# A change to a kernel

A Trainium2 kernel in raw Bass. Each change is traced through the code before it is run; then its result is given, and at the end why.

## The inputs

From the reference program:

~~~python
kernel_name = 'mk_metaformer_d1_conv_nhwc512_r4_15d77f'
_drawn_inputs = setup_inputs
def setup_inputs(seed: int=0):
    np.random.seed(seed)
    _w = jnp.asarray
    def _rec_inputs():
        import jax
        import jax.numpy as jnp
        _gk = jax.random.key(seed)
        x = -0.000125 + 0.9999 * jax.random.normal(jax.random.fold_in(_gk, 1), (16, 16, 16, 128), jnp.float32)
        return x
    x = _rec_inputs()
    def _L0_conv_setup():
        import jax, jax.numpy as jnp
        import numpy as np
        GROUPS = 8
        STRIDES = (1, 1)
        DILATION = (1, 1)
        key = jax.random.key(seed)
        k1, k2, k3 = jax.random.split(key, 3)
        inputs = jax.random.normal(k1, (16, 16, 16, 128), dtype=jnp.float32)
        kernel = jax.random.normal(k2, (3, 3, 128 // GROUPS, 128), dtype=jnp.float32) * 0.05
        bias = jax.random.normal(k3, (128,), dtype=jnp.float32) * 0.05
        return {'inputs': inputs, 'kernel': kernel, 'bias': bias}
    _L0_conv_all = _L0_conv_setup()
    _L0_conv_in = {k: v for k, v in _L0_conv_all.items() if k in ('kernel', 'bias')}
    del _L0_conv_all
    def _L0_ffn_setup():
        import jax, jax.numpy as jnp
        import numpy as np
        B, S, D, H, E, K = (2, 512, 128, 256, 8, 2)
        def _moe(x, router_w, w_gate, w_up, w_down):
            bsz, seq, d = x.shape
            flat = x.reshape(-1, d)
            logits = flat @ router_w.T
            topk_vals, topk_idx = jax.lax.top_k(logits, K)
            topk_w = jax.nn.softmax(topk_vals, axis=-1)
            s = flat.shape[0]
            dense_w = jnp.zeros((s, E), dtype=flat.dtype).at[jnp.arange(s)[:, None], topk_idx].add(topk_w)
            g = jnp.einsum('sd,edh->esh', flat, w_gate)
            u = jnp.einsum('sd,edh->esh', flat, w_up)
            y = jnp.einsum('esh,ehd->esd', jax.nn.silu(g) * u, w_down)
            out = jnp.einsum('esd,se->sd', y, dense_w)
            return out.reshape(bsz, seq, d)
        key = jax.random.key(seed)
        k1, k2, k3, k4, k5 = jax.random.split(key, 5)
        return {'x': jax.random.normal(k1, (B, S, D), dtype=jnp.float32), 'router_w': jax.random.normal(k2, (E, D), dtype=jnp.float32) * D ** (-0.5), 'w_gate': jax.random.normal(k3, (E, D, H), dtype=jnp.float32) * D ** (-0.5), 'w_up': jax.random.normal(k4, (E, D, H), dtype=jnp.float32) * D ** (-0.5), 'w_down': jax.random.normal(k5, (E, H, D), dtype=jnp.float32) * H ** (-0.5)}
    _L0_ffn_all = _L0_ffn_setup()
    _L0_ffn_in = {k: v for k, v in _L0_ffn_all.items() if k in ('router_w', 'w_gate', 'w_up', 'w_down')}
    del _L0_ffn_all
    return {'x': x, 'L0_conv_kernel': _L0_conv_in['kernel'], 'L0_conv_bias': _L0_conv_in['bias'], 'L0_ffn_router_w': _L0_ffn_in['router_w'], 'L0_ffn_w_gate': _L0_ffn_in['w_gate'], 'L0_ffn_w_up': _L0_ffn_in['w_up'], 'L0_ffn_w_down': _L0_ffn_in['w_down']}
def setup_inputs(seed=0):
    import zlib
    import numpy as np
    out = dict(_drawn_inputs(seed))
    spreads = {}
    factors = {}
    for name, (base, spread) in spreads.items():
        noise = np.random.default_rng([zlib.crc32(name.encode()), seed]).standard_normal(out[name].shape)
        drawn = base * np.exp(spread * noise) if base else spread * noise
        out[name] = jnp.asarray(drawn.astype(out[name].dtype))
    for name, factor in factors.items():
        out[name] = (out[name] * factor).astype(out[name].dtype)
    return out
~~~

## The kernel

This version passes the check below. Parts that the changes do not touch are left out, as marked.

~~~python
from contextlib import ExitStack
import numpy as np
import concourse.bass as bass
from concourse import mybir
ALU = mybir.AluOpType
ACT = mybir.ActivationFunctionType
AX = mybir.AxisListType
F32 = mybir.dt.float32
F32R = mybir.dt.float32r
F16 = mybir.dt.float16
U32 = mybir.dt.uint32
I32 = mybir.dt.int32
P = 128
IMG, HH, WW = 2, 16, 16
PAIRS = HH // 2
N = IMG * HH * WW
TT = N // P
CHUNKS = 8
TOK = CHUNKS * N
E = 8
H = 256
GROUPS = 8
GC = P // GROUPS
CH = 2
HC = P // CH
HG = GROUPS // CH
BANDS = 2 * 3
EPS_CONV, EPS_FFN = 1e-6, 1e-5
BATCHES = [(n, n + 1) for n in range(CHUNKS)]
LAST = len(BATCHES) - 1
BATCH_OF = [b for b, (c0, c1) in enumerate(BATCHES) for _ in range(c0, c1)]
PARTS = [(0, 4), (4, 7), (7, 8)]
PIECE = [4, 4, 2]
BT = max(c1 - c0 for c0, c1 in BATCHES) * TT
NT = [(c1 - c0) * TT for c0, c1 in PARTS]
GOFF = [c0 * N for c0, c1 in PARTS]
PIECES = [(g, i, i + PIECE[g]) for g in range(len(PARTS)) for i in range(0, NT[g], PIECE[g])]
FIRST_PIECE = [sum(p[0] < g for p in PIECES) for g in range(len(PARTS) + 1)]
YT0 = [0, 0, NT[1]]
CAP = TOK + P
FULL = -(-(2 * NT[0] * P - E * (P - 1)) // P) // 2 * 2
TILES = [FULL, 2 * CHUNKS * TT + E - 1 - FULL]
SLOTS = [(t + 1) // 2 for t in TILES]
FIRST = [sum(SLOTS[:r]) for r in range(len(TILES))]
UNITS = sum(SLOTS)
ROUND_OF_UNIT = [r for r, c in enumerate(SLOTS) for _ in range(c)]
COUNT = [min(2, TILES[r] - 2 * (u - FIRST[r])) for u, r in enumerate(ROUND_OF_UNIT)]
LAST_UNIT = [(2 * sum(NT[:g + 1]) + E - 2) // 2 for g in range(len(PARTS))]
SEGS = len(PARTS) * E
X_GROUPS = [(0, 1), (1, 2), (2, 4), (4, 6), (6, 8)]
POOL_GROUPS, POOL_BATCHES = 3, 1
EARLY = 4
DVE_PADS = 2
ROW = P + 3
ID, WEIGHT, RSTD = P, P + 1, P + 2
WROW = 2 * 2 * H + 2 * P
RING = 10
YB = 10
NOWHERE = 1 << 20
ADD_UNIT = 31
MAGIC = 1597463007.0
ROUNDER = 12582912.0
NEWTON_STEPS = 10
def metaformer_moe(nc, x_rows, x_cols, conv_k, conv_b, router, gate_up_w, down_w, out):
    zs = nc.dram_tensor("zs", [E * CAP + P, ROW], F32, kind="Internal").ap()
    yb = nc.dram_tensor("yb", [2 * TOK, P], F32, kind="Internal").ap()
    with ExitStack() as ctx:
        def sb(name, shape, dt=F32):
            return ctx.enter_context(nc.sbuf_tensor(name, shape, dt))
        def sem(name):
            return ctx.enter_context(nc.semaphore(name))
        ident = sb("ident", [P, P])
        centre = sb("centre", [P, P])
        ones, upper = sb("ones", [P, P], F16), sb("upper", [P, P], F16)
        expert_id = sb("expert_id", [P, E])
        ecap, estep = sb("ecap", [P, E]), sb("estep", [P, len(PARTS), E])
        tri = sb("tri", [P, SEGS, SEGS])
        tile_id, tile_row = sb("tile_id", [P, 1]), sb("tile_row", [P, 1])
# ... lines 79 to 109 left out
        held_sum = sb("held_sum", [P, E])
        passed = sb("passed", [P, len(BATCHES), E], F16)
        gap, gap_n, th = sb("gap", [P, BT]), sb("gap_n", [P, BT]), sb("th", [P, BT])
        chosen = sb("chosen", [P, 2, BT, E])
        slot_f = sb("slot_f", [P, 2, BT])
        slot = sb("slot", [P, 2, CHUNKS * TT], U32)
        till = sb("till", [P, len(PARTS) + 1, E])
        count, tiles_a = sb("count", [P, len(PARTS), E]), sb("tiles_a", [P, len(PARTS), E])
        full_a, full, upto = sb("full_a", [P, E]), sb("full", [P, E]), sb("upto", [P, E])
        seg_tiles, seg_row = sb("seg_tiles", [P, SEGS]), sb("seg_row", [P, SEGS + 1])
# ... lines 120 to 133 left out
        def bank(name, cols=N):
            return ctx.enter_context(nc.psum_tensor(name, [P, cols], F32))
        ps_z, ps_y0 = bank("ps_z"), bank("ps_y0")
        ps_gu0, ps_gu1 = bank("ps_gu0", 2 * N), bank("ps_gu1", 2 * N)
        ps_h, ps_y1 = bank("ps_h"), bank("ps_y1")
        ps_x = [ps_z[:], ps_y0[:]]
        ps_conv = [ps_gu0[:, 0:N], ps_gu0[:, N:2 * N]]
        ps_t, ps_w = ps_gu1[:, 0:N], [ps_gu1[:, 0:N]] + [ps_gu1[:, N:2 * N]] * (E - 1)
        ps_gu = [ps_gu0[:], ps_gu1[:]]
        ps_y = [ps_y0[:], ps_y1[:]]
        def ps_route(b):
            return (ps_h[:], ps_y1[:])[(b - LAST - 1) % 2]
        def logits_of(b):
            cols = (BATCHES[b][1] - BATCHES[b][0]) * TT * E
            return ps_route(b)[:, 0:cols].rearrange("p (t e) -> p t e", e=E)
        def ranks_of(b):
            cols = (BATCHES[b][1] - BATCHES[b][0]) * TT * E + E
            return ps_route(b)[:, BT * E:BT * E + cols].rearrange("p (t e) -> p t e", e=E)
        def ends_of(b):
            return ranks_of(b)[:, (BATCHES[b][1] - BATCHES[b][0]) * TT, :]
        def table_of(r):
            return ps_route((PARTS[0][1] - 1, LAST)[r])[:, 2 * P:N]
        x_loaded = [sem(f"x_loaded{n}") for n in range(CHUNKS)]
        xc_loaded = [sem(f"xc_loaded{n}") for n in range(CHUNKS)]
        ck_loaded, bias_loaded, rw_loaded = sem("ck_loaded"), sem("bias_loaded"), sem("rw_loaded")
        ew_loaded = [sem(f"ew_loaded{e}") for e in range(E)]
        down_loaded = sem("down_loaded")
        ident_zeroed, ident_ready, centre_ready = sem("ident_zeroed"), sem("ident_ready"), sem("centre_ready")
        pads_zeroed, neghalf_ready, nulls_ready = sem("pads_zeroed"), sem("neghalf_ready"), sem("nulls_ready")
        iod_ready, upper_ready, ids_ready = sem("iod_ready"), sem("upper_ready"), sem("ids_ready")
        own_ready, ckw_ready = sem("own_ready"), sem("ckw_ready")
        rstd1_warm = sem("rstd1_warm")
        rwT_ready, rwc_ready = sem("rwT_ready"), sem("rwc_ready")
        w_ready_ps, w_hi_ready, w_lo_ready = sem("w_ready_ps"), sem("w_hi_ready"), sem("w_lo_ready")
        bn1_ready, mv1_ready, ve1_ready, rstd1_made, rstd1_ready = (
            sem("bn1_ready"), sem("mv1_ready"), sem("ve1_ready"), sem("rstd1_made"), sem("rstd1_ready"))
        xn_ready, xnT_ready = sem("xn_ready"), sem("xnT_ready")
        pad_even, pad_odd = sem("pad_even"), sem("pad_odd")
        conv_ready, relu_ready, t_ready = sem("conv_ready"), sem("relu_ready"), sem("t_ready")
        t_rows_ready, t_copied, logits_ready = sem("t_rows_ready"), sem("t_copied"), sem("logits_ready")
        bn2_ready, mv2_ready, ve2_ready, rstd2_made, newton_step = (
            sem("bn2_ready"), sem("mv2_ready"), sem("ve2_ready"), sem("rstd2_made"), sem("newton_step"))
        sorted_ready, chosen_ready, oh_ready, mask_ready, rank_ready, slot_step, slots_ready = (
            sem("sorted_ready"), sem("chosen_ready"), sem("oh_ready"), sem("mask_ready"), sem("rank_ready"),
            sem("slot_step"), sem("slots_ready"))
        held_summed, passed_ready = sem("held_summed"), sem("passed_ready")
        gap_made, gap_ready, th_ready, w_ready = sem("gap_made"), sem("gap_ready"), sem("th_ready"), sem("w_ready")
        scattered = [sem(f"scattered{n}") for n in range(CHUNKS)]
        counted, tiles_step = sem("counted"), sem("tiles_step")
        table_step, entry_ready, table_ps_ready, table_ready, regions_ready = (
            sem("table_step"), sem("entry_ready"), sem("table_ps_ready"), sem("table_ready"), sem("regions_ready"))
        nulls_stored = sem("nulls_stored")
        zt_loaded = [sem(f"zt_loaded{r}") for r in range(RING)]
        zT_ready, z_hi_ready, z_lo_ready = sem("zT_ready"), sem("z_hi_ready"), sem("z_lo_ready")
        gu_ready, sg_ready, h_ready, hps_ready, hT_ready = (
            sem("gu_ready"), sem("sg_ready"), sem("h_ready"), sem("hps_ready"), sem("hT_ready"))
        yps_ready, y_ready = sem("yps_ready"), sem("y_ready")
        y_stored = [sem(f"y_stored{b}") for b in range(YB)]
        yt_loaded = [sem(f"yt_loaded{i}") for i in range(len(PIECES))]
        first_added, rows_ready, out_stored = sem("first_added"), sem("rows_ready"), sem("out_stored")
        def tiles_of(chunks):
            return slice(chunks[0] * TT, chunks[1] * TT)
        parities = [(slice(0, HC), 0), (slice(HC, P), 1)]
        banded = "p (q j w) -> p q j w"
        block = ctx.enter_context(nc.Block())
        def stored_by(u):
            return sum(16 * COUNT[v] for v in range(u % YB, u + 1, YB))
        def loaded_by(u):
            return sum(16 * COUNT[v] for v in range(u % RING, u + 1, RING))
# ... lines 203 to 208 left out
        def _(sp):
# ... lines 210 to 278 left out
            chunks_landed(PARTS[0])
            sp.wait_ge(table_ready, 1)
            load_round(0, 8)
            pad_regions()
            load_round(8, FIRST[1])
            chunks_landed((PARTS[0][1], CHUNKS))
            sp.wait_ge(nulls_stored, 16 * (E + 1))
            sp.wait_ge(table_ready, 2)
            load_round(FIRST[1], 32)
            gather_rows(0)
# ... lines 289 to 292 left out
            store_rows(2)
            sp.wait_ge(out_stored, 16 * len(PIECES))
        @block.tensor
        def _(pe):
# ... lines 297 to 299 left out
            def transpose_x(n):
                pe.wait_ge(xn_ready, n + 1)
                if n >= 2:
                    pe.wait_ge(pad_even, n - 1)
                    pe.wait_ge(pad_odd, n - 1)
                for q in range(TT):
                    last = nc.tensor.transpose(ps_x[n % 2][:, q * P:(q + 1) * P], xn[n % 2][:, q, :], ident[:])
                last.then_inc(xnT_ready, 1)
            def conv(n, h):
                if h == 0:
                    pe.wait_ge(pad_even, n + 1)
                    pe.wait_ge(pad_odd, n + 1)
                if n >= 1:
                    pe.wait_ge(relu_ready, CH * (n - 1) + h + 1)
                dst = ps_conv[h][:, 0:N // CH].rearrange(banded, q=IMG, j=PAIRS)
                for k in range(BANDS):
                    below, dx = divmod(k, 3)
                    last = nc.tensor.matmul(
                        dst, ckw[:, h * BANDS + k, :],
                        pad[n % 2][:, h * IMG:(h + 1) * IMG, below:below + PAIRS, dx:dx + WW],
                        start=k == 0, stop=k == BANDS - 1)
                last.then_inc(conv_ready, 1)
            def transpose_t(n):
                pe.wait_ge(t_ready, n + 1)
                if n >= 1:
                    pe.wait_ge(t_copied, 2 * n)
                else:
                    pe.wait_ge(w_lo_ready, 1)
                for t in range(TT):
                    last = nc.tensor.transpose(ps_t[:, t * P:(t + 1) * P], xc[:, n, t * P:(t + 1) * P], ident[:])
                last.then_inc(t_rows_ready, 1)
            def logits(n):
                b = BATCH_OF[n]
                if n == BATCHES[b][0] and b >= 2:
                    pe.wait_ge(slots_ready, b - 1)
                    if b - 2 == PARTS[0][1] - 1:
                        pe.wait_ge(table_ready, 1)
                pe.wait_ge(t_ready, n + 1)
                for t in range(TT):
                    last = nc.tensor.matmul(logits_of(b)[:, (n - BATCHES[b][0]) * TT + t, :],
                                            xc[:, n, t * P:(t + 1) * P], rwc[:], start=True, stop=True)
                last.then_inc(logits_ready, 1)
            def centre_weights(e):
                pe.wait_ge(ew_loaded[e], 16)
                if e >= 2:
                    pe.wait_ge(w_lo_ready, e)
                nc.tensor.matmul(ps_w[e], centre[:], ew[:, e], start=True, stop=True).then_inc(w_ready_ps, 1)
            def rank(b):
                held = (BATCHES[b][1] - BATCHES[b][0]) * TT
                pe.wait_ge(mask_ready, b + 1)
                pe.wait_ge(passed_ready, b + 1)
                dst = ranks_of(b)
                nc.tensor.matmul(dst, upper[:], mask[:, BT - held:BT + 1, :], start=True, stop=False)
                nc.tensor.matmul(dst, ones[:], passed[:, b:b + 1, :].broadcast_to([P, held + 1, E]),
                                 start=False, stop=False)
                for t in range(held):
                    last = nc.tensor.matmul(dst[:, t + 1:held + 1, :], ones[:],
                                            mask[:, BT - held + t:BT - held + t + 1, :].broadcast_to([P, held - t, E]),
                                            start=False, stop=t == held - 1)
                last.then_inc(rank_ready, 1)
            def table(r):
                pe.wait_ge(entry_ready, r + 1)
                for c in range(2):
                    last = nc.tensor.matmul(table_of(r)[0:1, c * TILES[r]:(c + 1) * TILES[r]],
                                            entry[0:TILES[r], c:c + 1], ident[0:TILES[r], 0:TILES[r]],
                                            start=True, stop=True)
                last.then_inc(table_ps_ready, 1)
            def experts_of(first, last):
                r = ROUND_OF_UNIT[first]
                i = 2 * (first - FIRST[r])
                held = sum(COUNT[first:last])
                pe.wait_ge(table_ready, r + 1)
                _, at = nc.values_load_multi_w_load_instructions(
                    tab[r][0:1, i:i + held], engines=[mybir.EngineType.PE], min_val=0, max_val=(E - 1) * WROW,
                    skip_runtime_bounds_check_because="the table's experts are clamped to the last one on the chip")
                return {u: at[2 * (u - first):2 * (u - first) + COUNT[u]] for u in range(first, last)}
            def transpose_z(u):
                pe.wait_ge(zt_loaded[u % RING], loaded_by(u))
                if u >= 1:
                    pe.wait_ge(z_hi_ready, u)
                    pe.wait_ge(z_lo_ready, u)
                for s in range(COUNT[u]):
                    last = nc.tensor.transpose(ps_z[:, s * P:(s + 1) * P], zt[:, u % RING, s, 0:P], ident[:])
                last.then_inc(zT_ready, 1)
            def gate_up(u, at):
                pe.wait_ge(z_hi_ready, u + 1)
                pe.wait_ge(z_lo_ready, u + 1)
                if u >= 2:
                    pe.wait_ge(h_ready, u - 1)
                for s in range(COUNT[u]):
                    hi, lo = wall[:, bass.ds(at[s], 2 * H)], wall[:, bass.ds(at[s] + 2 * H, 2 * H)]
                    dst = ps_gu[u % 2][:, s * N:(s + 1) * N]
                    nc.tensor.matmul(dst, z_lo[u % 2][:, s, :], hi, start=True, stop=False)
                    nc.tensor.matmul(dst, z_hi[u % 2][:, s, :], hi, start=False, stop=False)
                    last = nc.tensor.matmul(dst, z_hi[u % 2][:, s, :], lo, start=False, stop=True)
                last.then_inc(gu_ready, 1)
            def transpose_h(u):
                pe.wait_ge(h_ready, u + 1)
                if u == 0:
                    pe.wait_ge(slots_ready, LAST)
                    pe.wait_ge(counted, 2)
                if u >= 1:
                    pe.wait_ge(hT_ready, u)
                for q in range(2 * COUNT[u]):
                    last = nc.tensor.transpose(ps_h[:, q * P:(q + 1) * P],
                                               hh[u % 2][:, q // 2, q % 2 * P:(q % 2 + 1) * P], ident[:])
                last.then_inc(hps_ready, 1)
            def down(u, at):
                pe.wait_ge(hT_ready, u + 1)
                if u == 1:
                    pe.wait_ge(table_ready, 2)
                if u >= 2:
                    pe.wait_ge(y_ready, u - 1)
                for s in range(COUNT[u]):
                    for j in range(2):
                        last = nc.tensor.matmul(ps_y[u % 2][:, s * P:(s + 1) * P], hT[u % 2][:, s, j * P:(j + 1) * P],
                                                wall[:, bass.ds(at[s] + 4 * H + j * P, P)].bitcast(F32),
                                                start=j == 0, stop=j == 1)
                last.then_inc(yps_ready, 1)
            pe.wait_ge(ident_ready, 1)
            keep_warm(10)
            pe.wait_ge(rw_loaded, 16)
            pe.wait_ge(centre_ready, 2)
            nc.tensor.matmul(ps_h[:, 0:E], centre[:], rwT[:], start=True, stop=True).then_inc(rwT_ready, 1)
            keep_warm(6)
            centre_weights(0)
# ... lines 426 to 431 left out
            centre_weights(2)
            pe.wait_ge(rwc_ready, 1)
            logits(0)
            transpose_t(0)
            pe.wait_ge(upper_ready, 4)
            for n in range(1, CHUNKS):
                conv(n, 0)
                if n >= 2:
                    logits(n - 1)
                    transpose_t(n - 1)
                else:
                    rank(0)
                    centre_weights(3)
                if n + 1 < CHUNKS:
                    transpose_x(n + 1)
                conv(n, 1)
                if EARLY + n - 1 < E:
                    centre_weights(EARLY + n - 1)
                if n >= 2:
                    rank(n - 1)
                if n == PARTS[0][1] + 1:
                    table(0)
            at = {}
            pe.wait_ge(pad_even, CHUNKS - 1)
            pe.wait_ge(pad_odd, CHUNKS - 1)
            transpose_z(0)
            logits(CHUNKS - 1)
            transpose_t(CHUNKS - 1)
            pe.wait_ge(relu_ready, CH * CHUNKS)
            pe.wait_ge(w_hi_ready, E)
            pe.wait_ge(w_lo_ready, E)
            pe.wait_ge(down_loaded, 16)
            for u in range(UNITS + 2):
                if u < UNITS and u % 4 == 0:
                    at.update(experts_of(u, min(u + 4, UNITS)))
                if u == 3:
                    table(1)
                if u + 1 < UNITS:
                    transpose_z(u + 1)
                if u == 1:
                    pe.wait_ge(t_copied, 2 * CHUNKS)
                if u < UNITS:
                    gate_up(u, at[u])
                if u == 0:
                    rank(LAST)
                if 1 <= u <= UNITS:
                    transpose_h(u - 1)
                if u >= 2:
                    down(u - 2, at[u - 2])
        @block.scalar
        def _(act):
            def normalise_x(n):
                group = [i for i, (c0, c1) in enumerate(X_GROUPS) if c0 <= n < c1][0]
                act.wait_ge(rstd1_ready, group + 1)
                if n >= 2:
                    act.wait_ge(xnT_ready, n - 1)
                out4 = xn[n % 2][:].rearrange("p (h b) (k c) -> p h b k c", h=CH, k=2)
                for t in range(TT):
                    i = n * TT + t
                    last = nc.scalar.activation(out4[:, :, t // 2, t % 2, :],
                                                xt[:, i, :].rearrange("p (h c) -> p h c", h=CH),
                                                ACT.Identity, bias=nmr1[:, i:i + 1], scale=rstd1[:, i:i + 1])
                last.then_inc(xn_ready, 1)
            def pads(n):
                act.wait_ge(xnT_ready, n + 1)
                if n >= 2:
                    act.wait_ge(conv_ready, CH * (n - 1))
                for rows_of, par in parities[:1 if n < DVE_PADS else 2]:
                    nc.scalar.copy(pad[n % 2][rows_of, :, par:par + PAIRS, 1:1 + WW],
                                   ps_x[n % 2][rows_of, :].rearrange(banded, q=CH * IMG, j=PAIRS)
                                   ).then_inc((pad_even, pad_odd)[par], 1)
            def conv_relu(n, h):
                act.wait_ge(conv_ready, CH * n + h + 1)
                if h == 0 and n >= 2:
                    act.wait_ge(t_ready, n - 1)
                for rows_of, par in parities:
                    last = nc.scalar.activation(
                        relu[n % 2][h * HC:(h + 1) * HC, :].rearrange("p (b k m) -> p b k m", b=IMG, k=2)[:, :, par, :],
                        ps_conv[h][rows_of, 0:N // CH].rearrange("p (b m) -> p b m", b=IMG),
                        ACT.Relu, bias=bias[rows_of, h:h + 1])
                last.then_inc(relu_ready, 1)
            def copy_rows(n):
                act.wait_ge(t_rows_ready, n + 1)
                for k in range(2):
                    nc.scalar.copy(rows[:, k, n * TT:(n + 1) * TT, 0:P], ps_t.rearrange("p (t c) -> p t c", t=TT)
                                   ).then_inc(t_copied, 1)
            def row_scalars(b):
                i, c = tiles_of(BATCHES[b]), (BATCHES[b][1] - BATCHES[b][0]) * TT
                act.wait_ge(gap_ready, b + 1)
                nc.scalar.copy(rows[:, :, i, RSTD], rstd2[:, i].rearrange("p (o t) -> p o t", o=1)
                               .broadcast_to([P, 2, c]))
                if b >= 1:
                    act.wait_ge(w_ready, b)
                nc.scalar.activation(th[:], gap_n[:], ACT.Tanh, scale=0.5).then_inc(th_ready, 1)
                act.wait_ge(th_ready, b + 1)
                nc.scalar.activation(rows[:, 0, i, WEIGHT], th[:, 0:c], ACT.Identity, bias=half[:, 0:1],
                                     scale=half[:, 0:1])
                nc.scalar.activation(rows[:, 1, i, WEIGHT], th[:, 0:c], ACT.Identity, bias=half[:, 0:1],
                                     scale=half[:, 1:2]).then_inc(w_ready, 1)
            def weight_heads(e):
                act.wait_ge(w_ready_ps, e + 1)
                nc.scalar.copy(wall3[:, e, 0:2 * H], ps_w[e]).then_inc(w_hi_ready, 1)
            def z_heads(u):
                c = COUNT[u] * P
                act.wait_ge(zT_ready, u + 1)
                if u >= 2:
                    act.wait_ge(gu_ready, u - 1)
                nc.scalar.copy(z_hi[u % 2][:].rearrange("p s c -> p (s c)")[:, 0:c], ps_z[:, 0:c]
                               ).then_inc(z_hi_ready, 1)
            def silu(u):
                act.wait_ge(gu_ready, u + 1)
                if u >= 2:
                    act.wait_ge(h_ready, u - 1)
                for s in range(COUNT[u]):
                    last = nc.scalar.activation(sg[u % 2][:, s, :], ps_gu[u % 2][:, s * N:s * N + H], ACT.Silu,
                                                scale=zt[:, u % RING, s, RSTD:RSTD + 1])
                last.then_inc(sg_ready, 1)
# ... lines 549 to 567 left out
            act.wait_ge(bias_loaded, 16)
            conv_relu(0, 0)
            conv_relu(0, 1)
            pads(1)
            weight_heads(2)
            copy_rows(0)
            normalise_x(2)
            for n in range(1, CHUNKS):
                conv_relu(n, 0)
                if n >= 2:
                    copy_rows(n - 1)
                else:
                    row_scalars(0)
                if n + 1 < CHUNKS:
                    pads(n + 1)
                if n == 1:
                    weight_heads(3)
                conv_relu(n, 1)
                if n + 2 < CHUNKS:
                    normalise_x(n + 2)
                if EARLY + n - 1 < E:
                    weight_heads(EARLY + n - 1)
                if n >= 2:
                    row_scalars(n - 1)
            z_heads(0)
            copy_rows(CHUNKS - 1)
            for u in range(UNITS + 2):
                if u + 1 < UNITS:
                    z_heads(u + 1)
                if u < UNITS:
                    silu(u)
                if u == 1:
                    row_scalars(LAST)
                if u >= 2:
                    y_rows(u - 2)
            for u in range(UNITS - YB, UNITS):
                act.wait_ge(y_stored[u % YB], stored_by(u))
            for piece in range(FIRST_PIECE[2], FIRST_PIECE[3]):
                for k in range(2):
                    gather_row(act, piece, k)
        @block.vector
        def _(dve):
            def stats_x(n):
# ... lines 611 to 619 left out
            def variance_x(group):
                i = tiles_of(X_GROUPS[group])
                dve.wait_ge(mv1_ready, X_GROUPS[group][1])
                nc.vector.tensor_scalar(ve1[:, i], mv1[:, i, 1], 1.0, EPS_CONV, ALU.mult, ALU.add
                                        ).then_inc(ve1_ready, 1)
            newtons = [0]
            def inverse_root(v, dst):
# ... lines 627 to 632 left out
                for k in range(3):
                    to = dst if k == 2 else r_next
                    dve.wait_ge(newton_step, s + 3 * k + 1)
                    nc.vector.scalar_tensor_tensor(square[:, 0:c], r, -0.5, r, ALU.mult, ALU.mult
# ... lines 637 to 644 left out
            def shift_x(group):
                i = tiles_of(X_GROUPS[group])
                if group < POOL_GROUPS:
                    dve.wait_ge(rstd1_made, group + 1)
                else:
                    dve.wait_ge(ve1_ready, group + 1)
                    inverse_root(ve1[:, i], rstd1[:, i])
                nc.vector.scalar_tensor_tensor(nmr1[:, i], mv1[:, i, 0], -1.0, rstd1[:, i], ALU.mult, ALU.mult
                                               ).then_inc(rstd1_ready, 1)
            def pad_odds(n):
                rows_of, par = parities[1]
                dve.wait_ge(xnT_ready, n + 1)
                nc.vector.tensor_copy(pad[n % 2][rows_of, :, par:par + PAIRS, 1:1 + WW],
                                      ps_x[n % 2][rows_of, :].rearrange(banded, q=CH * IMG, j=PAIRS)
                                      ).then_inc(pad_odd, 1)
            def residual(n):
                dve.wait_ge(relu_ready, CH * (n + 1))
                dve.wait_ge(xc_loaded[n], 16)
                nc.vector.tensor_tensor(xc[:, n, :], relu[n % 2][:], xc[:, n, :], ALU.add).then_inc(t_ready, 1)
            def stats_t(n):
                dve.wait_ge(t_copied, 2 * n + 1)
                if n >= 1:
                    dve.wait_ge(mv2_ready, n)
                for t in range(TT):
                    nc.vector.bn_stats(bn2[:, t, :], xt[:, n * TT + t, :]).then_inc(bn2_ready, 1)
                dve.wait_ge(bn2_ready, (n + 1) * TT)
                for t in range(TT):
                    last = nc.vector.bn_aggr(mv2[:, n * TT + t, :], bn2[:, t, :])
                last.then_inc(mv2_ready, 1)
            def deviation_t(b):
                i = tiles_of(BATCHES[b])
                dve.wait_ge(mv2_ready, BATCHES[b][1])
                nc.vector.tensor_scalar(ve2[:, i], mv2[:, i, 1], 1.0, EPS_FFN, ALU.mult, ALU.add
                                        ).then_inc(ve2_ready, 1)
                if b >= POOL_BATCHES:
                    dve.wait_ge(ve2_ready, b + 1)
                    inverse_root(ve2[:, i], rstd2[:, i])
            def top_two(b):
                c0, c = BATCHES[b][0] * TT, (BATCHES[b][1] - BATCHES[b][0]) * TT
                done = c0 + c
                logits = logits_of(b)
                dve.wait_ge(logits_ready, BATCHES[b][1])
                if b >= 1:
                    dve.wait_ge(gap_made, b)
                    dve.wait_ge(oh_ready, b)
                for t in range(c):
                    nc.vector.max(sorted_l[:, t, :], logits[:, t, :]).then_inc(sorted_ready, 1)
                dve.wait_ge(sorted_ready, done)
                for t in range(c):
                    nc.vector.max_index(sorted_e[:, t, :], sorted_l[:, t, :], logits[:, t, :]
                                        ).then_inc(chosen_ready, 1)
                nc.vector.tensor_tensor(gap[:, 0:c], sorted_l[:, 0:c, 0], sorted_l[:, 0:c, 1], ALU.subtract
                                        ).then_inc(gap_made, 1)
                dve.wait_ge(chosen_ready, done)
                for k in range(2):
                    last = nc.vector.tensor_tensor(
                        oh[:, k, 0:c], expert_id[:].rearrange("p (o e) -> p o e", o=1).broadcast_to([P, c, E]),
                        sorted_e[:, 0:c, k:k + 1].broadcast_to([P, c, E]), ALU.is_equal)
                last.then_inc(oh_ready, 1)
                dve.wait_ge(oh_ready, b + 1)
                if b >= 1:
                    dve.wait_ge(rank_ready, b)
                    dve.wait_ge(held_summed, b)
                nc.vector.tensor_tensor(mask[:, BT - c:BT, :], oh[:, 0, 0:c], oh[:, 1, 0:c], ALU.add
                                        ).then_inc(mask_ready, 1)
            def scale_gap(b):
                c = (BATCHES[b][1] - BATCHES[b][0]) * TT
                dve.wait_ge(gap_made, b + 1)
                if b < POOL_BATCHES:
                    dve.wait_ge(rstd2_made, b + 1)
                if b >= 1:
                    dve.wait_ge(th_ready, b)
                nc.vector.tensor_tensor(gap_n[:, 0:c], gap[:, 0:c], rstd2[:, tiles_of(BATCHES[b])], ALU.mult
                                        ).then_inc(gap_ready, 1)
            def slots(b):
                i, c = tiles_of(BATCHES[b]), (BATCHES[b][1] - BATCHES[b][0]) * TT
                dve.wait_ge(rank_ready, b + 1)
                nc.vector.tensor_tensor(chosen[:, :, 0:c], oh[:, :, 0:c],
                                        ranks_of(b)[:, 0:c, :].rearrange("p (o t) e -> p o t e", o=1)
                                        .broadcast_to([P, 2, c, E]), ALU.mult).then_inc(slot_step, 1)
                dve.wait_ge(slot_step, 2 * b + 1)
                nc.vector.tensor_reduce(slot_f[:, :, 0:c], chosen[:, :, 0:c], AX.X, ALU.add).then_inc(slot_step, 1)
                dve.wait_ge(slot_step, 2 * b + 2)
                nc.vector.tensor_copy(slot[:, :, i], slot_f[:, :, 0:c]).then_inc(slots_ready, 1)
            def pass_on(b):
                c = (BATCHES[b][1] - BATCHES[b][0]) * TT
# ... lines 731 to 735 left out
                nc.vector.tensor_tensor(passed[:, b + 1, :], passed[:, b, :], held_sum[:], ALU.add
                                        ).then_inc(passed_ready, 1)
            def count_tiles(g):
                b = PARTS[g][1] - 1
                dve.wait_ge(rank_ready, b + 1)
                nc.vector.tensor_tensor(count[:, g], ends_of(b), ecap[:], ALU.subtract).then_inc(counted, 1)
                if b == LAST:
                    nc.vector.tensor_copy(base_i[:], ends_of(b)[0:1, :]).then_inc(regions_ready, 1)
                dve.wait_ge(counted, g + 1)
                nc.vector.tensor_scalar(tiles_a[:, g], count[:, g], 1.0 / P, 127.0 / 256, ALU.mult, ALU.add
                                        ).then_inc(tiles_step, 1)
                dve.wait_ge(tiles_step, 2 * g + 1)
                nc.vector.tensor_scalar(till[:, g + 1], tiles_a[:, g], ROUNDER, ROUNDER, ALU.add, ALU.subtract
                                        ).then_inc(tiles_step, 1)
            def first_table():
                dve.wait_ge(counted, 1)
                nc.vector.tensor_scalar(full_a[:], count[:, 0], 1.0 / P, -127.0 / 256, ALU.mult, ALU.add
                                        ).then_inc(table_step, 1)
# ... lines 754 to 764 left out
                dve.wait_ge(table_step, 5)
                nc.vector.tensor_scalar(upto[:], ends[:, 0:E], float(FULL), None, ALU.min).then_inc(table_step, 1)
                nc.vector.tensor_scalar(passed_by[:, 0, 0:E], ends[:, 0:E], tile_id[:], float(WROW),
                                        ALU.is_le, ALU.mult)
                nc.vector.scalar_tensor_tensor(passed_by[:, 1, 0:E], ends[:, 0:E], tile_id[:], skip[:, 0:E],
                                               ALU.is_le, ALU.mult).then_inc(table_step, 1)
                dve.wait_ge(table_step, 7)
                nc.vector.tensor_reduce(entry_s[:], passed_by[:, :, 0:E], AX.X, ALU.add).then_inc(table_step, 1)
                nc.vector.tensor_copy(till[:, 0, 0:1], upto[:, 0:1])
                nc.vector.tensor_tensor(till[:, 0, 1:E], upto[:, 1:E], upto[:, 0:E - 1], ALU.subtract
                                        ).then_inc(table_step, 1)
                dve.wait_ge(table_step, 8)
                nc.vector.tensor_scalar(entry[:, 0:1], entry_s[:, 0:1], float((E - 1) * WROW), None, ALU.min)
                nc.vector.tensor_scalar(entry[:, 1:2], entry_s[:, 1:2], tile_row[:], float(E * CAP),
                                        ALU.add, ALU.min).then_inc(entry_ready, 1)
            def second_table():
                dve.wait_ge(tiles_step, 2 * len(PARTS))
                dve.wait_ge(table_step, 9)
                by_part = "p (g e) -> p g e"
                nc.vector.tensor_tensor(seg_tiles[:].rearrange(by_part, e=E), till[:, 1:], till[:, 0:len(PARTS)],
                                        ALU.subtract).then_inc(table_step, 1)
                nc.vector.scalar_tensor_tensor(
                    seg_row[:, 0:SEGS].rearrange(by_part, e=E), till[:, 0:len(PARTS)], float(P),
                    ecap[:].rearrange("p (o e) -> p o e", o=1).broadcast_to([P, len(PARTS), E]), ALU.mult, ALU.add
                ).then_inc(table_step, 1)
                dve.wait_ge(table_step, 10)
                nc.vector.tensor_tensor(tri_t[:], tri[:],
                                        seg_tiles[:].rearrange("p (o s) -> p o s", o=1).broadcast_to([P, SEGS, SEGS]),
                                        ALU.mult).then_inc(table_step, 1)
                dve.wait_ge(table_step, 11)
                nc.vector.tensor_tensor(seg_gap[:], seg_row[:, 1:], seg_row[:, 0:SEGS], ALU.subtract
                                        ).then_inc(table_step, 1)
                dve.wait_ge(table_step, 13)
                nc.vector.tensor_reduce(ends[:], tri_t[:], AX.X, ALU.add).then_inc(table_step, 1)
                nc.vector.scalar_tensor_tensor(skip[:], seg_tiles[:], -float(P), seg_gap[:], ALU.mult, ALU.add
                                               ).then_inc(table_step, 1)
                dve.wait_ge(table_step, 15)
                nc.vector.scalar_tensor_tensor(passed_by[:, 0], ends[:], tile_id[:],
                                               estep[:].rearrange("p g e -> p (g e)"), ALU.is_le, ALU.mult)
                nc.vector.scalar_tensor_tensor(passed_by[:, 1], ends[:], tile_id[:], skip[:], ALU.is_le, ALU.mult
                                               ).then_inc(table_step, 1)
                dve.wait_ge(table_step, 16)
                nc.vector.tensor_reduce(entry_s[:], passed_by[:], AX.X, ALU.add).then_inc(table_step, 1)
                dve.wait_ge(table_step, 17)
                nc.vector.tensor_scalar(entry_row[:], entry_s[:, 1:2], tile_row[:], seg_row[:, 0:1], ALU.add, ALU.add
                                        ).then_inc(table_step, 1)
                dve.wait_ge(table_ps_ready, 1)
                nc.vector.tensor_scalar(entry[:, 0:1], entry_s[:, 0:1], float((E - 1) * WROW), None, ALU.min)
                dve.wait_ge(table_step, 18)
                nc.vector.tensor_scalar(entry[:, 1:2], entry_row[:], float(E * CAP), None, ALU.min
                                        ).then_inc(entry_ready, 1)
            def table_row(g):
                dve.wait_ge(table_ps_ready, g + 1)
                nc.vector.tensor_copy(tab[g][:], table_of(g)[0:1, 0:2 * TILES[g]]).then_inc(table_ready, 1)
            def weight_tails(e):
                dve.wait_ge(w_hi_ready, e + 1)
                nc.vector.tensor_tensor(wall3[:, e, 2 * H:4 * H], ps_w[e], wall3[:, e, 0:2 * H].bitcast(F32),
                                        ALU.subtract).then_inc(w_lo_ready, 1)
            def z_tails(u):
                c = COUNT[u] * P
                dve.wait_ge(z_hi_ready, u + 1)
                if u >= 2:
                    dve.wait_ge(gu_ready, u - 1)
                nc.vector.tensor_tensor(z_lo[u % 2][:].rearrange("p s c -> p (s c)")[:, 0:c], ps_z[:, 0:c],
                                        z_hi[u % 2][:].rearrange("p s c -> p (s c)")[:, 0:c].bitcast(F32), ALU.subtract
                                        ).then_inc(z_lo_ready, 1)
            def gated(u):
                dve.wait_ge(sg_ready, u + 1)
                if u >= 2:
                    dve.wait_ge(hps_ready, u - 1)
                for s in range(COUNT[u]):
                    last = nc.vector.scalar_tensor_tensor(
                        hh[u % 2][:, s, :], ps_gu[u % 2][:, s * N + H:(s + 1) * N], zt[:, u % RING, s, RSTD:RSTD + 1],
                        sg[u % 2][:, s, :], ALU.mult, ALU.mult)
                last.then_inc(h_ready, 1)
            def h_cols(u):
                c = COUNT[u]
                dve.wait_ge(hps_ready, u + 1)
                if u >= 2:
                    dve.wait_ge(yps_ready, u - 1)
                nc.vector.tensor_copy(hT[u % 2][:, 0:c, :].rearrange("p s c -> p (s c)"), ps_h[:, 0:c * H]
                                      ).then_inc(hT_ready, 1)
            def add_rows(piece):
                g, i0, i1 = PIECES[piece]
                lo = PARTS[g][0] * TT
                sums = xt[:, lo + i0:lo + i1, :]
                dve.wait_ge(yt_loaded[piece], 32)
                nc.vector.tensor_tensor(sums, sums, yt[:, 0, YT0[g] + i0:YT0[g] + i1, :], ALU.add
                                        ).then_inc(first_added, 1)
                dve.wait_ge(first_added, piece + 1)
                nc.vector.tensor_tensor(sums, sums, yt[:, 1, YT0[g] + i0:YT0[g] + i1, :], ALU.add
                                        ).then_inc(rows_ready, 1)
# ... lines 857 to 871 left out
            dve.wait_ge(rwT_ready, 1)
            nc.vector.tensor_copy(rwc[:], ps_h[:, 0:E]).then_inc(rwc_ready, 1)
            shift_x(1)
            stats_x(2)
# ... lines 876 to 880 left out
            residual(0)
            shift_x(2)
            weight_tails(2)
            top_two(0)
            stats_t(0)
            deviation_t(0)
            slots(0)
            scale_gap(0)
            pass_on(0)
            weight_tails(3)
            stats_x(4)
            stats_x(5)
            variance_x(3)
            shift_x(3)
            for n in range(1, CHUNKS):
                residual(n)
                if n >= 2:
                    if n == PARTS[1][1]:
                        count_tiles(1)
                    slots(n - 1)
                    pass_on(n - 1)
                if EARLY + n - 1 < E:
                    weight_tails(EARLY + n - 1)
                if n in (1, 2):
                    stats_x(n + 5)
                if n == 3:
                    variance_x(4)
                    shift_x(4)
                if n == PARTS[0][1]:
                    count_tiles(0)
                    first_table()
                if n == PARTS[0][1] + 1:
                    table_row(0)
                if n == CHUNKS - 1:
                    z_tails(0)
                top_two(n)
                if n < CHUNKS - 1:
                    stats_t(n)
                    deviation_t(n)
                    scale_gap(n)
            for u in range(UNITS + 2):
                if u == 3:
                    table_row(1)
                if u + 1 < UNITS:
                    z_tails(u + 1)
                if u < UNITS:
                    gated(u)
                if u == 0:
                    stats_t(CHUNKS - 1)
                    deviation_t(LAST)
                    scale_gap(LAST)
                if u == 1:
                    slots(LAST)
                if u == 2:
                    count_tiles(2)
                    second_table()
                if 1 <= u <= UNITS:
                    h_cols(u - 1)
                if 0 <= u - ADD_UNIT < FIRST_PIECE[1]:
                    add_rows(u - ADD_UNIT)
            for piece in range(FIRST_PIECE[1], len(PIECES)):
                add_rows(piece)
        @block.gpsimd
        def _(pool):
            last_row = nc.gpsimd.to_reg(E * CAP - 1)
            last_token = nc.gpsimd.to_reg(2 * TOK - 1)
            def rstd_x(group):
                i = tiles_of(X_GROUPS[group])
                pool.wait_ge(ve1_ready, group + 1)
                nc.gpsimd.tensor_tensor(rstd1[:, i], ve1[:, i], neghalf[:, 0:i.stop - i.start], ALU.pow
                                        ).then_inc(rstd1_made, 1)
            def rstd_t(b):
                i = tiles_of(BATCHES[b])
                pool.wait_ge(ve2_ready, b + 1)
                nc.gpsimd.tensor_tensor(rstd2[:, i], ve2[:, i], neghalf[:, 0:i.stop - i.start], ALU.pow
                                        ).then_inc(rstd2_made, 1)
            def dispatch(n):
                b = BATCH_OF[n]
                pool.wait_ge(slots_ready, b + 1)
                pool.wait_ge(w_ready, b + 1)
                pool.wait_ge(t_copied, 2 * (n + 1))
# ... lines 962 to 1020 left out
            nc.gpsimd.memset(estep[:, :, 0:E - 1], float(WROW)).then_inc(iod_ready, 1)
            nc.gpsimd.memset(estep[:, 0:len(PARTS) - 1, E - 1], -float((E - 1) * WROW)).then_inc(iod_ready, 1)
            nc.gpsimd.memset(estep[:, len(PARTS) - 1, E - 1:E], 0.0).then_inc(iod_ready, 1)
            nc.gpsimd.iota(tile_id[:], pattern=[[0, 1]], base=0, channel_multiplier=1,
                           allow_small_or_imprecise_dtypes=True).then_inc(iod_ready, 1)
# ... lines 1026 to 1033 left out
            rstd_t(0)
            pool.wait_ge(ids_ready, 2 * len(PARTS))
            for n in range(CHUNKS):
                dispatch(n)
            for u in range(UNITS):
                combine_rows(u)
def kernel(x, L0_conv_kernel, L0_conv_bias, L0_ffn_router_w, L0_ffn_w_gate, L0_ffn_w_up, L0_ffn_w_down):
# ... lines 1041 to 1048 left out
    arrays = {
# ... lines 1050 to 1052 left out
        "conv_b": np.tile(np.asarray(L0_conv_bias).reshape(CH, HC).T, (2, 1)),
# ... lines 1054 to 1059 left out
    args = [nc.dram_tensor(k, a.shape, mybir.dt.from_np(a.dtype), kind="ExternalInput").ap()
            for k, a in arrays.items()]
    out = nc.dram_tensor("out", [TOK, P], F32, kind="ExternalOutput").ap()
# ... lines 1063 to 1067 left out
~~~

## The check

Each version is built for the chip and then run in the instruction-level simulator with its race detector on. The run must end, and the outputs must be finite and agree with the reference within bounds. A version can fail by a data race, a semaphore race, a deadlock, NaN or inf, wrong values, a read of memory that it has not written, or a refusal by the build. The simulator fills memory that was never written with NaN and refuses most reads of bytes that still belong to an earlier tile.

## Change 1, to the kernel above

~~~diff
--- before.py
+++ after.py
@@ -58,6 +58,7 @@
 YB = 10
 NOWHERE = 1 << 20
 ADD_UNIT = 31
+SECOND_TABLE = 3
 MAGIC = 1597463007.0
 ROUNDER = 12582912.0
 NEWTON_STEPS = 10
@@ -152,7 +153,7 @@
         def ends_of(b):
             return ranks_of(b)[:, (BATCHES[b][1] - BATCHES[b][0]) * TT, :]
         def table_of(r):
-            return ps_route((PARTS[0][1] - 1, LAST)[r])[:, 2 * P:N]
+            return (ps_route(PARTS[0][1] - 1), ps_h[:])[r][:, 2 * P:N]
         x_loaded = [sem(f"x_loaded{n}") for n in range(CHUNKS)]
         xc_loaded = [sem(f"xc_loaded{n}") for n in range(CHUNKS)]
         ck_loaded, bias_loaded, rw_loaded = sem("ck_loaded"), sem("bias_loaded"), sem("rw_loaded")
@@ -398,6 +399,8 @@
                 if u == 0:
                     pe.wait_ge(slots_ready, LAST)
                     pe.wait_ge(counted, 2)
+                if u == SECOND_TABLE + 3:
+                    pe.wait_ge(table_ready, 2)
                 if u >= 1:
                     pe.wait_ge(hT_ready, u)
                 for q in range(2 * COUNT[u]):
@@ -407,7 +410,8 @@
             def down(u, at):
                 pe.wait_ge(hT_ready, u + 1)
                 if u == 1:
-                    pe.wait_ge(table_ready, 2)
+                    pe.wait_ge(slots_ready, LAST + 1)
+                    pe.wait_ge(counted, len(PARTS))
                 if u >= 2:
                     pe.wait_ge(y_ready, u - 1)
                 for s in range(COUNT[u]):
@@ -444,6 +448,10 @@
                     centre_weights(3)
                 if n + 1 < CHUNKS:
                     transpose_x(n + 1)
+                else:
+                    pe.wait_ge(pad_even, CHUNKS - 1)
+                    pe.wait_ge(pad_odd, CHUNKS - 1)
+                    transpose_z(0)
                 conv(n, 1)
                 if EARLY + n - 1 < E:
                     centre_weights(EARLY + n - 1)
@@ -451,30 +459,29 @@
                     rank(n - 1)
                 if n == PARTS[0][1] + 1:
                     table(0)
-            at = {}
-            pe.wait_ge(pad_even, CHUNKS - 1)
-            pe.wait_ge(pad_odd, CHUNKS - 1)
-            transpose_z(0)
-            logits(CHUNKS - 1)
-            transpose_t(CHUNKS - 1)
+            at = experts_of(0, 4)
             pe.wait_ge(relu_ready, CH * CHUNKS)
             pe.wait_ge(w_hi_ready, E)
             pe.wait_ge(w_lo_ready, E)
             pe.wait_ge(down_loaded, 16)
-            for u in range(UNITS + 2):
+            gate_up(0, at[0])
+            transpose_z(1)
+            logits(CHUNKS - 1)
+            transpose_t(CHUNKS - 1)
+            for u in range(1, UNITS + 2):
                 if u < UNITS and u % 4 == 0:
                     at.update(experts_of(u, min(u + 4, UNITS)))
-                if u == 3:
-                    table(1)
                 if u + 1 < UNITS:
                     transpose_z(u + 1)
+                if u == SECOND_TABLE + 4:
+                    pe.wait_ge(hT_ready, u - 1)
+                    table(1)
                 if u == 1:
+                    rank(LAST)
                     pe.wait_ge(t_copied, 2 * CHUNKS)
                 if u < UNITS:
                     gate_up(u, at[u])
-                if u == 0:
-                    rank(LAST)
-                if 1 <= u <= UNITS:
+                if u <= UNITS:
                     transpose_h(u - 1)
                 if u >= 2:
                     down(u - 2, at[u - 2])
@@ -580,6 +587,8 @@
                     row_scalars(0)
                 if n + 1 < CHUNKS:
                     pads(n + 1)
+                else:
+                    z_heads(0)
                 if n == 1:
                     weight_heads(3)
                 conv_relu(n, 1)
@@ -589,10 +598,10 @@
                     weight_heads(EARLY + n - 1)
                 if n >= 2:
                     row_scalars(n - 1)
-            z_heads(0)
+            z_heads(1)
             copy_rows(CHUNKS - 1)
             for u in range(UNITS + 2):
-                if u + 1 < UNITS:
+                if 1 <= u < UNITS - 1:
                     z_heads(u + 1)
                 if u < UNITS:
                     silu(u)
@@ -777,7 +786,7 @@
                 nc.vector.tensor_scalar(entry[:, 0:1], entry_s[:, 0:1], float((E - 1) * WROW), None, ALU.min)
                 nc.vector.tensor_scalar(entry[:, 1:2], entry_s[:, 1:2], tile_row[:], float(E * CAP),
                                         ALU.add, ALU.min).then_inc(entry_ready, 1)
-            def second_table():
+            def segments():
                 dve.wait_ge(tiles_step, 2 * len(PARTS))
                 dve.wait_ge(table_step, 9)
                 by_part = "p (g e) -> p g e"
@@ -787,6 +796,7 @@
                     seg_row[:, 0:SEGS].rearrange(by_part, e=E), till[:, 0:len(PARTS)], float(P),
                     ecap[:].rearrange("p (o e) -> p o e", o=1).broadcast_to([P, len(PARTS), E]), ALU.mult, ALU.add
                 ).then_inc(table_step, 1)
+            def segment_ends():
                 dve.wait_ge(table_step, 10)
                 nc.vector.tensor_tensor(tri_t[:], tri[:],
                                         seg_tiles[:].rearrange("p (o s) -> p o s", o=1).broadcast_to([P, SEGS, SEGS]),
@@ -798,6 +808,7 @@
                 nc.vector.tensor_reduce(ends[:], tri_t[:], AX.X, ALU.add).then_inc(table_step, 1)
                 nc.vector.scalar_tensor_tensor(skip[:], seg_tiles[:], -float(P), seg_gap[:], ALU.mult, ALU.add
                                                ).then_inc(table_step, 1)
+            def second_table():
                 dve.wait_ge(table_step, 15)
                 nc.vector.scalar_tensor_tensor(passed_by[:, 0], ends[:], tile_id[:],
                                                estep[:].rearrange("p g e -> p (g e)"), ALU.is_le, ALU.mult)
@@ -893,6 +904,8 @@
             variance_x(3)
             shift_x(3)
             for n in range(1, CHUNKS):
+                if n == CHUNKS - 1:
+                    z_tails(0)
                 residual(n)
                 if n >= 2:
                     if n == PARTS[1][1]:
@@ -912,30 +925,30 @@
                 if n == PARTS[0][1] + 1:
                     table_row(0)
                 if n == CHUNKS - 1:
-                    z_tails(0)
+                    z_tails(1)
                 top_two(n)
-                if n < CHUNKS - 1:
-                    stats_t(n)
-                    deviation_t(n)
-                    scale_gap(n)
+                stats_t(n)
+                deviation_t(n)
+                scale_gap(n)
             for u in range(UNITS + 2):
-                if u == 3:
+                if 1 <= u < UNITS - 1:
+                    z_tails(u + 1)
+                if u == SECOND_TABLE + 4:
                     table_row(1)
-                if u + 1 < UNITS:
-                    z_tails(u + 1)
                 if u < UNITS:
                     gated(u)
-                if u == 0:
-                    stats_t(CHUNKS - 1)
-                    deviation_t(LAST)
-                    scale_gap(LAST)
                 if u == 1:
                     slots(LAST)
-                if u == 2:
-                    count_tiles(2)
-                    second_table()
                 if 1 <= u <= UNITS:
                     h_cols(u - 1)
+                if u == 1:
+                    count_tiles(2)
+                if u == SECOND_TABLE:
+                    segments()
+                if u == SECOND_TABLE + 1:
+                    segment_ends()
+                if u == SECOND_TABLE + 2:
+                    second_table()
                 if 0 <= u - ADD_UNIT < FIRST_PIECE[1]:
                     add_rows(u - ADD_UNIT)
             for piece in range(FIRST_PIECE[1], len(PIECES)):
~~~

### Trace

1. The diff, in order.
- `SECOND_TABLE = 3`, a new constant.
- `table_of(1)` moves from ps_y1 to `ps_h[:, 256:512]`.
- `transpose_h(6)` gains `table_ready >= 2`.
- `down(1)` swaps `table_ready >= 2` for `slots_ready >= 8` and `counted >= 3`.
- PE: `transpose_z(0)` goes into n == 7, ahead of `conv(7, 1)`. `experts_of(0, 4)`, `gate_up(0)` and `transpose_z(1)` precede `logits(7)` and `transpose_t(7)`. `rank(LAST)` sits at u == 1. `table(1)` sits at u == 7 behind `hT_ready >= 6`.
- ACT: `z_heads(0)` at n == 7, `z_heads(1)` after the loop, later ones from u == 1.
- DVE: `second_table` is split in three (u = 3, 4, 5). `z_tails(0)` moves ahead of `residual(7)` within n == 7, and `z_tails(1)` moves into n == 7, as do `stats_t`, `deviation_t` and `scale_gap` of chunk 7. `table_row(1)` is at u == 7, and `count_tiles(2)` at u == 1 after `h_cols(0)`.

2. Sizes. N = 512, TT = 4, NT = [16, 12, 4], FULL = 24, TILES = [24, 47], SLOTS = [12, 24], UNITS = 36. The second table takes 2*47 = 94 columns of the 256 offered, so ps_h columns 256..349, one bank. `ps_route(b)` gives ps_h for even b and ps_y1 for odd b; table 0 (b = 3) stays in ps_y1.

3. Does table(1) hit ps_h while it is in use? `transpose_h(5)`, at PE u = 6, fills columns 0..511 and `h_cols(5)` reads them. PE u = 7 waits `hT_ready >= 6`, which is h_cols(5) done, before `table(1)`. The next writer is `transpose_h(6)`, also at u = 7, and its argument equals SECOND_TABLE + 3 = 6, so it waits `table_ready >= 2`, set by `table_row(1)`. Both matmuls use start=True; clearing the bank's bits harms no open group. The two waits bracket the table on both sides.

4. Can that bracket deadlock? DVE u = 7 runs z_tails(8), table_row(1), gated(7), h_cols(6). z_tails(8) needs z_heads(8), which needs transpose_z(8) (before table(1) on PE) and `gu_ready >= 7` (gate_up(6), u = 6). table(1) needs `entry_ready >= 2` from DVE u = 5, and h_cols(5) from DVE u = 6. Nothing DVE does before table_row(1) needs gate_up(7). transpose_z(8) needs unit 8 loaded, which SP issues after `pad_regions()`. `regions_ready` comes from DVE u = 1, and dispatch(7)'s printed waits (slots_ready 8, w_ready 8, t_copied 16) are met by u = 1 work. pad_regions and load_round bodies are left out; no printed line ties units 8 to 11 to table 2. SP waits for table 2 only before `load_round(FIRST[1], 32)`, unit 12 on, first needed at PE u = 11.

5. ps_y1 before `down(1)`. Its last routing use is rank(7), read by slots(7), `count[:, 2]` and then `tensor_copy(base_i[:], ends_of(b)[0:1, :])`. `counted` is incremented by the subtract, which is issued before the base_i copy. Can down(1) overwrite ps_y1 under that copy? down(1) also waits `hT_ready >= 2`, from h_cols(1) at DVE u = 2, after count_tiles(2) at u = 1. The Trainium skill's PSUM page calls VectorE's queue strict FIFO, and its VectorE page says a following op does not start until the pipe empties. h_cols(1)'s completion therefore comes after the copy's read. Moreover the DVE itself waits `counted >= 3`, then `tiles_step` 5, between them. The read is closed by hT_ready.

6. PE tail. At n = 7: conv(7,0) waits pad counts of 8, so pads(6), the last reader of ps_z as ps_x[0], is finished; the added waits of 7 also say it. transpose_z(0) writes ps_z. gate_up(0) writes both banks of ps_gu0 after `relu_ready >= 16`, hence after every conv_relu; wall is complete by w_hi 8, w_lo 8 and down_loaded. transpose_z(1) waits z_hi 1 and z_lo 1. logits(7) waits slots_ready 6 and t_ready 8; its bank's earlier user b = 5 is consumed. transpose_t(7) waits t_copied 14 and writes ps_gu1; gate_up(1) waits t_copied 16. transpose_h(0) keeps slots_ready 7 and counted 2, covering ranks_of(6). No bank is shared live.

7. Deadlock in n = 7? DVE starts with z_tails(0), needing ACT's z_heads(0), which follows conv_relu(7,0) and copy_rows(6). Those need conv(7,0), transpose_t(6), and t_ready 7 from residual(6), DVE n = 6. transpose_z(0) needs unit 0: table_ready 1 (DVE n = 5) and chunks 0..3, whose dispatch needs slots_ready 4 and w_ready 4. conv(7,1) needs relu_ready 14; then conv_relu(7,1) brings 16, and residual(7) and gate_up(0) go on. ACT's row_scalars(6) needs gap_ready 7 from DVE n = 6, then z_heads(1) needs transpose_z(1), which needs only z_lo 1. DVE z_tails(1) follows; top_two(7) needs logits(7), whose t_ready 8 precedes it; stats_t(7) needs t_copied 15 from copy_rows(7); scale_gap(7) needs th_ready 7 from row_scalars(6). Every edge points backwards.

8. Loop entry. PE u = 1: transpose_z(2) needs z_hi 2 and z_lo 2; rank(7) needs mask 8 and passed 8, both from DVE n = 7. ACT u = 1: z_heads(2) overwrites z_hi[0] after gu_ready 1. slots(7) needs rank_ready 8, issued before gate_up(1). row_scalars(7) needs gap_ready 8. Heads and tails cover 0, 1, then 2..35 once each; u = 35 adds none. `at` holds units 0..3, updated at 4, 8 and so on; expert registers for 12 wait table_ready 2, long set.

9. Split of the second table. table_step: segments 10, 11; segment_ends 12, 13, 14, 15; second_table from 15 to 18. Each wait sits where its value exists. `by_part` is used only inside segments; the other rearranges carry literal strings. till[:, 3] is from count_tiles(2), with tiles_step 6. The printed work between them (z_tails, gated, h_cols) touches none of ends, skip, seg_row or passed_by. The undisplayed sb declarations name separate tensors through `sb`, as printed ones do; an alias there cannot be judged.

10. Weighing. No fault was found. The riskiest new access is table(1) in ps_h between two uses by transpose_h, closed by `pe.wait_ge(hT_ready, u - 1)` before and `table_ready, 2` after; next is down(1) against the base_i copy, closed by hT_ready 2. The left-out SP helpers carry the remaining doubt. The forecast is a pass.

Verdict before the run: it passes the check (chance of passing: 88 in 100).

### Result

The version passed the check.

## Why change 1 passed

A near version failed with a data race:

~~~text
PsumBankConflict: PSUM bank conflict (core 0): DVE READ(ps_z) and the earlier PE WRITE(ps_z) both use PSUM bank 0, partitions 0-31, and nothing orders them: the earlier instruction is PE instruction #373 and engine DVE is only synchronized with PE instructions through #367.
Prior Instruction I-1597 :  PE Matmult out=[dt.float32@ps_z_set+128:[[512, 128], [1, 128]]] in=[dt.float32@ident_set:[[128, 128], [1, 128]], dt.float32@zt_set+2227:[[2620, 128], [1, 128]]] start_tensor_calc=True stop_tensor_calc=True is_transpose=True tile_size=(128, 128) tile_position=(0, 0)  update:S[zT_ready]++1
[cut]
~~~

From that version to this one:

~~~diff
--- before.py
+++ after.py
@@ -154,5 +154,5 @@
             return ranks_of(b)[:, (BATCHES[b][1] - BATCHES[b][0]) * TT, :]
         def table_of(r):
-            return (ps_route(PARTS[0][1] - 1), ps_z[:])[r][:, 2 * P:N]
+            return (ps_route(PARTS[0][1] - 1), ps_h[:])[r][:, 2 * P:N]
         x_loaded = [sem(f"x_loaded{n}") for n in range(CHUNKS)]
         xc_loaded = [sem(f"xc_loaded{n}") for n in range(CHUNKS)]
@@ -400,4 +400,6 @@
                     pe.wait_ge(slots_ready, LAST)
                     pe.wait_ge(counted, 2)
+                if u == SECOND_TABLE + 3:
+                    pe.wait_ge(table_ready, 2)
                 if u >= 1:
                     pe.wait_ge(hT_ready, u)
@@ -470,8 +472,9 @@
                 if u < UNITS and u % 4 == 0:
                     at.update(experts_of(u, min(u + 4, UNITS)))
-                if u == SECOND_TABLE + 3:
-                    table(1)
                 if u + 1 < UNITS:
                     transpose_z(u + 1)
+                if u == SECOND_TABLE + 4:
+                    pe.wait_ge(hT_ready, u - 1)
+                    table(1)
                 if u == 1:
                     rank(LAST)
@@ -931,4 +934,6 @@
                 if 1 <= u < UNITS - 1:
                     z_tails(u + 1)
+                if u == SECOND_TABLE + 4:
+                    table_row(1)
                 if u < UNITS:
                     gated(u)
@@ -945,6 +950,4 @@
                 if u == SECOND_TABLE + 2:
                     second_table()
-                if u == SECOND_TABLE + 3:
-                    table_row(1)
                 if 0 <= u - ADD_UNIT < FIRST_PIECE[1]:
                     add_rows(u - ADD_UNIT)
~~~

`table(1)` now occupies columns 256 to 349 of `ps_h`, a bank that `transpose_h` and `h_cols` use every unit. `pe.wait_ge(hT_ready, u - 1)`, that is `hT_ready >= 6`, puts it after `h_cols(5)`. In `transpose_h(6)`, `pe.wait_ge(table_ready, 2)` holds the next PE write until `table_row(1)` has read the bank.

In the near version the table sat in `ps_z`, and `table_row(1)` stood at the end of DVE u = 6, after `z_tails(7)` at that trip's start. `transpose_z(8)` waits only for its load and for `z_hi_ready` and `z_lo_ready` of 8, which `z_tails(7)` completes, so it could write `ps_z` while `table_row(1)` read other columns. The message fits: one ring slot is 2 * 131 = 262 elements, and `zt_set+2227` = 8 * 262 + 131, the second tile of unit 8, written at `ps_z_set+128`. The DVE instruction is not named, but the counts point to `table_row(1)`: back from #373 stand the two transposes of `transpose_z(8)` and the four matmuls of `down(4)`, so #367 is the last transpose of `transpose_h(5)`, on which `h_cols(5)` waits just before `table_row(1)`. `z_tails(8)` is ordered through `z_hi_ready`.

The rule comes from the message and from the Trainium skill's PSUM page: two engines on one bank and quadrant need an order even at disjoint columns. By that page a TensorE write overlapping a VectorE read also raises an error on trn2; this kernel's chip behaviour was not run.

The trace in hindsight. The forecast was right. Step 3 decided it, naming both waits around the table.

Step 5, "a following op does not start until the pipe empties": the VectorE page adds that a next op that is not held starts earlier. The wait on `counted` there does not cover the `base_i` copy either; the strict FIFO queue and `hT_ready >= 2` carry the argument.

Step 7, "needs only z_lo 1": `transpose_z(1)` also waits for its load and `z_hi_ready` 1, and stands behind `gate_up(0)` and its waits. None of these closes a cycle.

Step 4 rested on the left-out `pad_regions` and `load_round`, step 9 on left-out declarations. The pass settles both doubts for the simulator.

To carry over. When a short-lived table moves into a PSUM bank that a pipeline reuses, check for a wait on the bank's last reader before the table's write, and for a wait on the table's reader before the next write to any column of that bank.
